# Four attention, recurrent and mixture-of-experts layers over 4×512 tokens

A Trainium2 kernel in raw Bass, and a series of changes to it. Each change is traced through the code, then its result is given.

The kernel keeps the residual of 4×512 tokens in `X` and applies attention layers, a 512-step recurrence and two mixture-of-experts blocks to it. `Queues` collects one instruction list per engine. `op` gives each engine instruction a semaphore increment and returns a token, `dma` does the same in steps of 16, and `_put` turns tokens into waits. PSUM is used as eight banks, and `free[bk]` holds the tokens of the instructions that last read a bank. `attention` and `experts` are generators: the attention loop advances over 64 (batch, head) items, weights trailing row maxima by `lag`, and `load`, `maxima`, `value_group` and the expert steps are spun a step at a time between them. In `experts`, rows are scattered to `xd`, loaded through `XG`, transposed into `XGT`, passed through `HB` and `HT`, stored to `yd` and gathered back into `X`.

## The inputs

The reference program's inputs, by name, type and shape:

~~~text
L0_attn_x: float32 [4, 512, 128]
L0_attn_Wq: float32 [128, 128]
L0_attn_Wk: float32 [128, 128]
L0_attn_Wv: float32 [128, 128]
L0_attn_Wo: float32 [128, 128]
L0_attn_W_down_kv: float32 [128, 32]
L0_attn_W_up_k: float32 [32, 128]
L0_attn_W_up_v: float32 [32, 128]
L0_ffn_U1: float32 [128, 32]
L0_ffn_V1: float32 [32, 512]
L0_ffn_b1: float32 [512]
L0_ffn_U2: float32 [512, 32]
L0_ffn_V2: float32 [32, 128]
L0_ffn_b2: float32 [128]
L1_attn_u: float32 [128]
L1_attn_W: float32 [384, 128]
L1_attn_b: float32 [384]
L1_attn_gamma: float32 [128]
L1_attn_beta: float32 [128]
L1_ffn_w_gate: float32 [352, 128]
L1_ffn_w_up: float32 [352, 128]
L1_ffn_w_down: float32 [128, 352]
L2_attn_basis_q: float32 [32, 128]
L2_attn_phase_q: float32 [128, 32]
L2_attn_amp_q: float32 [128, 32]
L2_attn_basis_k: float32 [32, 128]
L2_attn_phase_k: float32 [128, 32]
L2_attn_amp_k: float32 [128, 32]
L2_attn_basis_v: float32 [32, 128]
L2_attn_phase_v: float32 [128, 32]
L2_attn_amp_v: float32 [128, 32]
L2_attn_basis_o: float32 [32, 128]
L2_attn_phase_o: float32 [128, 32]
L2_attn_amp_o: float32 [128, 32]
L2_ffn_router_w: float32 [128, 32]
L2_ffn_w_gate: float32 [32, 128, 96]
L2_ffn_w_up: float32 [32, 128, 96]
L2_ffn_w_down: float32 [32, 96, 128]
L2_ffn_sh_gate: float32 [128, 256]
L2_ffn_sh_up: float32 [128, 256]
L2_ffn_sh_down: float32 [256, 128]
L2_ffn_sh_gate_w: float32 [128, 1]
L3_attn_wq: float32 [128, 128]
L3_attn_bq: float32 [128]
L3_attn_wk: float32 [128, 128]
L3_attn_bk: float32 [128]
L3_attn_wv: float32 [128, 128]
L3_attn_bv: float32 [128]
L3_attn_wo: float32 [128, 128]
L3_attn_bo: float32 [128]
L3_attn_rot_cos: float32 [512, 4]
L3_attn_rot_sin: float32 [512, 4]
L3_ffn_Wg: float32 [128, 16]
L3_ffn_W1: float32 [16, 128, 256]
L3_ffn_b1: float32 [16, 256]
L3_ffn_W11: float32 [16, 128, 256]
L3_ffn_b11: float32 [16, 256]
L3_ffn_W2: float32 [16, 256, 128]
L3_ffn_b2: float32 [16, 128]
L3_ffn_Ws1: float32 [128, 512]
L3_ffn_bs1: float32 [512]
L3_ffn_Ws11: float32 [128, 512]
L3_ffn_bs11: float32 [512]
L3_ffn_Ws2: float32 [512, 128]
L3_ffn_bs2: float32 [128]
~~~

## The kernel

This version passes the check below. Parts that the changes do not touch are left out, as marked.

~~~python
import numpy as np
from contextlib import ExitStack
import concourse.bass as bass
from concourse import mybir
F32 = mybir.dt.float32
BF16 = mybir.dt.bfloat16
I32 = mybir.dt.int32
ALU = mybir.AluOpType
ACT = mybir.ActivationFunctionType
AX = mybir.AxisListType
NB, S, D = 4, 512, 128
NT = NB * S // 128
H, DH = 16, 8
C0 = 10000.0
MAGIC = 12582912.0
NEG = -3.0e38
CH2 = 26
CH3 = 36
class Queues:
    def __init__(self, nc, ctx):
        self.nc, self.ctx = nc, ctx
        self.names = ("pe", "dve", "act", "pool", "sp")
        self.sem = {n: ctx.enter_context(nc.semaphore("q_" + n)) for n in self.names}
        self.count = {n: 0 for n in self.names}
        self.todo = {n: [] for n in self.names}
        self.seen = {n: {} for n in self.names}
# ... lines 27 to 45 left out
    def _put(self, en, fn, deps, inc):
        waits = self._waits(en, deps)
        def go(e):
            for sem, val in waits:
                e.wait_ge(sem, val)
            ins = fn(e)
            if inc is not None:
                ins.then_inc(*inc)
        self.todo[en].append(go)
    def call(self, en, fn, *deps):
        self.wait_only(en, *deps)
        self.todo[en].append(fn)
    def last(self, en):
        return (en, self.sem[en], self.count[en]) if self.count[en] else None
    def op(self, en, fn, *deps):
        self.count[en] += 1
        self._put(en, fn, deps, (self.sem[en], 1))
        return (en, self.sem[en], self.count[en])
    def quiet(self, en, fn, *deps):
        self._put(en, fn, deps, None)
    def group(self, name):
        return [name, self.ctx.enter_context(self.nc.semaphore("d_" + name)), 0]
    def dma(self, en, grp, out, in_, *deps, **kw):
        grp[2] += 16
        self._put(en, lambda e: e.dma_start(out, in_, **kw), deps, (grp[1], 16))
        return (grp[0], grp[1], grp[2])
    def wait_only(self, en, *deps):
        waits = self._waits(en, deps)
        def go(e):
            for sem, val in waits:
                e.wait_ge(sem, val)
        self.todo[en].append(go)
    def run(self, block):
        @block.tensor
        def _(e):
            for f in self.todo["pe"]:
                f(e)
        @block.vector
        def _(e):
            for f in self.todo["dve"]:
                f(e)
        @block.scalar
        def _(e):
            for f in self.todo["act"]:
                f(e)
        @block.gpsimd
        def _(e):
            for f in self.todo["pool"]:
                f(e)
        @block.sync
        def _(e):
            for f in self.todo["sp"]:
                f(e)
def program(nc, T, out):
    with ExitStack() as ctx:
        build(nc, ctx, T, out)
def build(nc, ctx, T, out):
    q = Queues(nc, ctx)
    def sb(name, shape, dt=F32):
        return ctx.enter_context(nc.sbuf_tensor(name, shape, dt))
    def dve(fn, *deps, chain=True):
        return q.op("dve", fn, *deps, q.last("dve") if chain else None)
    def act(fn, *deps, chain=True):
        return q.op("act", fn, *deps, q.last("act") if chain else None)
    def pool(fn, *deps, chain=True):
        return q.op("pool", fn, *deps, q.last("pool") if chain else None)
    def pe(fn, *deps):
        return q.op("pe", fn, *deps)
    def peq(fn, *deps):
        q.quiet("pe", fn, *deps)
    def mm(o, l, r, st=True, sp=True):
        return lambda e: e.matmul(o, l, r, start=st, stop=sp)
    def copy(en, o, i, *deps, chain=True):
        if en == "act":
            return act(lambda e: e.copy(o, i), *deps, chain=chain)
        if en == "pool":
            return pool(lambda e: e.tensor_copy(o, i), *deps, chain=chain)
        return dve(lambda e: e.tensor_copy(o, i), *deps, chain=chain)
    def tt(o, a, b, op, *deps, chain=True):
        return dve(lambda e: e.tensor_tensor(o, a, b, op), *deps, chain=chain)
    def ts(o, a, s1, s2, op0, op1, *deps, chain=True):
        if op1 is None:
            return dve(lambda e: e.tensor_scalar(o, a, s1, None, op0), *deps, chain=chain)
        return dve(lambda e: e.tensor_scalar(o, a, s1, s2, op0, op1), *deps, chain=chain)
    def stt(o, a, s, b, op0, op1, *deps, chain=True):
        return dve(lambda e: e.scalar_tensor_tensor(out=o, in0=a, scalar=s, in1=b, op0=op0, op1=op1),
                   *deps, chain=chain)
    def actf(o, i, f, *deps, chain=True, **kw):
        return act(lambda e: e.activation(o, i, f, **kw), *deps, chain=chain)
    X = sb("X", [128, NT, D])
    XN = sb("XN", [128, NT, D])
    XT = sb("XT", [128, NB * S])
    YT = XN[:, :, :].rearrange("p n d -> p (n d)")
    RA = sb("RA", [128, 22528])
    RB = sb("RB", [128, 13824])
    PR = [RA[:, 12288 + 2048 * i:12288 + 2048 * i + 2048].rearrange("p (a k) -> p a k", a=4) for i in range(5)]
# ... lines 142 to 146 left out
    QK = sb("QK", [128, 2, 512])
# ... lines 148 to 153 left out
    R = sb("R", [128, 512])
# ... lines 155 to 169 left out
    PS = ctx.enter_context(nc.psum_tensor("PS", [128, 8, 512], F32))
# ... lines 171 to 202 left out
    Y = RB[:, 2048:4096].rearrange("p (u j k) -> p u j k", u=2, j=2)
# ... lines 204 to 210 left out
    d_ones = nc.dram_tensor("d_ones", (3, 4, 512), BF16, kind="Internal").ap()
    t_ones = q.dma("sp", q.group("ones"), d_ones.rearrange("c h t -> (c h t)").rearrange("(p k) -> p k", p=128), oneb[:, 0:48], t_on1)
    NT2, NT3 = 96, 48
    xd = [nc.dram_tensor(f"xd{i}", (n * 128, 128), F32, kind="Internal").ap() for i, n in enumerate((NT2, NT3))]
    yd = [nc.dram_tensor(f"yd{i}", (n * 128, 128), F32, kind="Internal").ap() for i, n in enumerate((NT2, NT3))]
# ... lines 216 to 222 left out
    def stats(src, deps):
        for n in range(NT):
            dve(lambda e, n=n: e.bn_stats(st[:, n, :], src[:, n, :]), deps, chain=False)
        t = q.last("dve")
        for n in range(NT):
            dve(lambda e, n=n: e.bn_aggr(mv[:, n, :], st[:, n, :]), t, chain=False)
        t = ts(sd[:, :], mv[:, :, 1], 1e-5, None, ALU.add, None)
        t = act(lambda e: e.sqrt(sd[:, :], sd[:, :]), t)
        return dve(lambda e: e.reciprocal(rs[:, :], sd[:, :]), t)
    def norm(src, dst, deps):
        t = stats(src, deps)
        toks = []
        for n in range(NT):
            toks.append(ts(dst[:, n, :], src[:, n, :], mv[:, n, 0:1], rs[:, n:n + 1], ALU.subtract, ALU.mult, t, chain=False))
        return toks
    def transpose4(bk, srcs, deps):
        for j, s in enumerate(srcs):
            fn = lambda e, j=j, s=s: e.transpose(bank[bk][0:s.shape[-1], j * 128:j * 128 + s.shape[0]], s, ident[0:s.shape[0], 0:s.shape[0]])
            if j == len(srcs) - 1:
                t = pe(fn, deps, free[bk], t_c)
            else:
                peq(fn, deps, free[bk], t_c)
        return t
    def to_features(src, dst, toks, more=None):
        res = []
        for i in range(4):
            bk = 4 + i
            t = transpose4(bk, [src[:, 4 * i + j, :] for j in range(4)], toks[4 * i:4 * i + 4])
            t = copy("act" if i % 2 else "dve", dst[:, 512 * i:512 * i + 512], bank[bk], t, more, chain=False)
            free[bk] = [t]
            res.append(t)
        return res
    xl = [[] for _ in range(NT)]
    def back_to_x(b, src, dep, bk):
        t = transpose4(bk, [src[:, 128 * j:128 * j + 128] for j in range(4)], [dep])
        xv = X[:, 4 * b:4 * b + 4, :].rearrange("p n d -> p (n d)")
        t2 = tt(xv, bank[bk], xv, ALU.add, t, xl[4 * b:4 * b + 4])
        free[bk] = [t2]
        for j in range(4):
            xl[4 * b + j] = [t2]
        return t, t2
    scr = [nc.dram_tensor(f"scr{i}", (128, 3, 2, 512), BF16, kind="Internal").ap() for i in range(8)]
    scr3 = [nc.dram_tensor(f"scr3{i}", (8, 3, 2, 16, 16, 32), BF16, kind="Internal").ap() for i in range(4)]
    scm = [nc.dram_tensor(f"scm{i}", (3, 4, 512), BF16, kind="Internal").ap() for i in range(32)]
    def split_to_dram(layer, b, toks):
        g1 = q.group(f"s{layer * 4 + b}")
        t = pool(lambda e: e.tensor_copy(parts[:, 0, :, :], QK[:, :, :]), toks)
# ... lines 270 to 279 left out
    g_stk = [q.group(f"k{i}") for i in range(4)]
    def stack(layer, n, t_w, wait_buf):
        b, u = n // 4, n % 4
        g2 = g_stk[u]
        for c in range(9):
            for w in range(2):
                part = c // 3 if w == 0 else c % 3
                if layer < 2:
                    src = scr[layer * 4 + b][32 * u:32 * u + 32, part, w, :].rearrange("(h d) t -> d h t", d=8)
                else:
                    src = scr3[b][:, part, w, 4 * u:4 * u + 4, :, :].rearrange("d h g t -> d h (g t)")
                t_r = q.dma("sp", g2, stk[8 * c:8 * c + 8, u, w, :, :], src, t_w, wait_buf)
        if layer:
            t_r = q.dma("sp", g2, stk[72:75, u, 1, :, :], d_ones, t_ones, wait_buf)
        return t_r
    def spin(g):
        try:
            next(g)
            return True
        except StopIteration:
            return False
    def value_group(st, b, hg, finish):
        t1 = copy("act", OT4[:, :], bank[st["pvb"]], st["pv"], st.get("ot4"), chain=False)
        free[st["pvb"]] = [t1]
        yield
        t = transpose4(7, [OT4[:, 128 * j:128 * j + 128] for j in range(4)], [t1])
        st["ot4"] = t
# ... lines 307 to 313 left out
        if hg < 3:
            return
        yield
        t = transpose4(7, [Otok[:, j, :] for j in range(4)], [t3])
        st["otok"] = t
        if st["layer"] < 3:
            t = copy("act", OTf[:, :], bank[7], t, st.get("otf"), chain=False)
        else:
            t = copy("act", OTf[:, :].rearrange("p (t g) -> p g t", g=16), bank[7].rearrange("p (g t) -> p g t", g=16), t, st.get("otf"), chain=False)
        free[7] = [t]
        yield
        for x in finish(b, t, st):
            yield
    turns = [0]
    def turn():
        turns[0] = 6 - turns[0]
        return turns[0]
    def attention(layer, prep, finish, begin, rate=0.0, moe=None):
        st = {"layer": layer, "pvb": 6 if layer == 0 else 7, "otok": t_zero, "otf": t_tri}
        st_free = {}
        slot_free = [[begin] for _ in range(6)]
        pt_slot = [RB[:, 4096 + 2048 * i:4096 + 2048 * i + 2048].rearrange("p (a k) -> p a k", a=4) for i in range(4)] + PR[3:5]
        p_free = [[begin] for _ in range(3)]
        y_free = [None, None]
# ... lines 338 to 343 left out
        total = 64
        lidx = 0 if layer == 0 else layer - 1
        def unit(n):
            return (n // 4) % 4, n % 4
        def value_matmuls(g, slots):
            b = g // 4
            for kt in range(4):
                for j in range(4):
                    n = 4 * g + j
                    fn = mm(bank[st["pvb"]][32 * j:32 * j + 32, :], Vs[:, b % 2, kt, 9 * (n % 16):9 * (n % 16) + 32], slots(n)[:, kt, :], kt == 0, kt == 3)
                    if kt == 3 and j == 3:
                        t = pe(fn, evac_t[n], vready[b], free[st["pvb"]])
                    else:
# ... lines 357 to 359 left out
            running.append(value_group(st, b, g % 4, finish))
            if layer:
                spin(running[-1])
            return t
        def maxima(g):
# ... lines 365 to 370 left out
            nm_free[g % 3] = t
            yield
            o = bank[7].bitcast(BF16)[0:48, 0:128]
            t = pe(lambda e: e.transpose(o, k, identb[:, :]), t, free[7], t_ib)
# ... lines 375 to 383 left out
        def scores0(n, u):
# ... lines 385 to 389 left out
            src = PS[:, 2 * u:2 * u + 2, :]
            t1 = ts(Y[:, u, :, :], src, C0, -C0, ALU.min, ALU.max, t, y_free[u], chain=False)
            free[2 * u], free[2 * u + 1] = [t1], [t1]
            for j in range(2):
                qt = 2 * u + j
                t2 = dve(lambda e, j=j, qt=qt, u=u: e.tensor_tensor_reduce(
                    out=Y[:, u, j, :], in0=Y[:, u, j, :], in1=Dk[:, qt, :], scale=1.0, scalar=NEG,
                    op0=ALU.mult, op1=ALU.max, accum_out=mx[:, nb, qt:qt + 1]), t1, t_dec, nm_free.get((nb, u)), chain=False)
            st[("y", u)] = ts(nm[:, nb, 2 * u:2 * u + 2], mx[:, nb, 2 * u:2 * u + 2], -1.0, None, ALU.mult, None, t2, chain=False)
            st_free[n // 4] = q.last("pe")
        def exps0(n, u):
            pb, nb = n % 3, n % 4
            for j in range(2):
                qt = 2 * u + j
                t4 = actf(PR[pb][:, qt, :], Y[:, u, j, :], ACT.Exp, st[("y", u)], p_free[pb], chain=False, bias=nm[:, nb, qt:qt + 1])
            exp_t.setdefault(n, []).append(t4)
            y_free[u] = t4
            nm_free[(nb, u)] = t4
# ... lines 408 to 422 left out
        def stage0(n, k):
            for u in range(2):
                if n < total:
                    scores0(n, u)
                if 0 <= k < total:
                    turn0(k, u)
                if n < total:
                    exps0(n, u)
        def rowmax(n, qt):
            u, h = unit(n)
            g = n // 4
            bk = turn()
            t = pe(mm(bank[bk], stk[0:72, u, 0, h, 128 * qt:128 * qt + 128], stk[0:72, u, 1, h, :]), ready[n // 4], free[bk])
            c = 4 * (n % 4) + qt
            t = dve(lambda e: e.tensor_reduce(nmx[:, g % 3, c:c + 1], bank[bk], AX.X, ALU.max, negate=True),
                    t, nm_free.get(g % 3), chain=False)
            free[bk] = [t]
            st["nm"] = t
            if n % 4 == 3 and qt == 3:
                loading.append(maxima(g))
        def weights(n, kt):
            u, h = unit(n)
            bk = 1 + 4 * (kt % 2)
            t = pe(mm(bank[bk], stk[0:75, u, 1, h, 128 * kt:128 * kt + 128], stk[0:75, u, 0, h, :]), m_ready[n // 4], free[bk])
            t = actf(PR[n % 5][:, kt, :], bank[bk], ACT.Exp, t, slot_free[n % 5], chain=False)
            free[bk] = [t]
            evac_t.setdefault(n, []).append(t)
            st_free[n // 4] = q.last("pe")
        def stage2(n, k):
            for i in range(4):
                if n < total:
                    rowmax(n, i)
                if 0 <= k < total:
                    weights(k, i)
                advance(rate)
        def advance(n):
            st["credit"] += n
            while st["credit"] >= 1.0:
                st["credit"] -= 1.0
                for m in moe:
                    spin(m)
        def load(b):
            old = st.get("tw")
            for x in prep(b, st):
                if st.get("tw") is not old:
                    written[b] = st["tw"]
                yield
            written[b] = st["tw"]
            vready[b] = st["tv"]
        lag = 2 if layer == 0 else 8
        nslot = 6 if layer == 0 else 5
        slots = (lambda n: pt_slot[n % 6]) if layer == 0 else (lambda n: PR[n % 5])
        st["credit"] = 0.0
        for x in load(0):
            pass
        ready[0] = stack(lidx, 0, written[0], list(begin))
        yield
        for n in range(total + lag + 2):
            k = n - lag
            if n < total:
                if n % 16 == max(1, lag - 2) and n // 16 + 1 < 4:
                    loading.append(load(n // 16 + 1))
                u = n // 4 + 1
                if n % 4 == 0 and u < 16:
                    ready[u] = stack(lidx, u, written[u // 4], [st_free.get(u - 4), begin])
            (stage0 if layer == 0 else stage2)(n, k)
            if k >= 4 and k % 4 == 0 and k <= total:
                t = value_matmuls(k // 4 - 1, slots)
                for j in range(4):
                    slot_free[(k - 4 + j) % nslot] = [t]
            for gs in (loading, running):
                for g in list(gs):
                    if not spin(g):
                        gs.remove(g)
        while running:
            for g in list(running):
                if not spin(g):
                    running.remove(g)
        for m in moe or ():
            while spin(m):
                pass
    tn = norm(X, XN, [t_x])
    xt = to_features(XN, XT, tn)
    t_wkv = tt(W4[:, 1, :], W4[:, 1, :], W4[:, 2, :], ALU.add, t_c)
    def bs(b):
        return slice(512 * b, 512 * b + 512)
    Hb = PR[0]
    small = R
    th = None
    tprev = None
    for b in range(4):
        t = pe(mm(bank[0][0:32, :], U1, XT[:, bs(b)]), xt[b], t_w0, free[0])
        tp = copy("dve", R[0:32, :], bank[0][0:32, :], t, tprev)
        free[0] = [tp]
        hg = []
        for c in range(4):
            t = pe(mm(bank[1 + c % 2], V1[:, 128 * c:128 * c + 128], R[0:32, :]), tp, free[1 + c % 2])
            t = actf(Hb[:, c, :], bank[1 + c % 2], ACT.Gelu_apprx_tanh, t, th, bias=b1c[:, c:c + 1])
            free[1 + c % 2] = [t]
            hg.append(t)
        tprev = q.last("pe")
        for c in range(4):
            th = pe(mm(bank[3][0:32, :], U2[:, c, :], Hb[:, c, :], c == 0, c == 3), hg[c], free[3])
        t = copy("dve", R[32:64, :], bank[3][0:32, :], th, tprev)
        free[3] = [t]
        t2 = copy("dve", OT4[0:32, :], R[32:64, :], t, tprev)
        t = pe(mm(bank[0], V2, OT4[0:32, :]), t2, free[0])
        tprev = t
        t = ts(YT[:, bs(b)], bank[0], b2c, None, ALU.add, None, t, xt)
        free[0] = [t]
    y0 = t
    def prep0(b, st):
        buf, w_v = b % 2, st.get(("v", b % 2))
        sc = float(np.float32(1.0) / (np.sqrt(np.float32(128.0)) + np.float32(1e-8)))
        t = pe(mm(bank[7], W4[:, 0, :], XT[:, bs(b)]), xt[b], t_c, free[7])
        t1 = act(lambda e: e.mul(QK[:, 0, :], bank[7], sc), t, st.get("qk"))
        free[7] = [t1]
        yield
        t = pe(mm(bank[7], W4[:, 1, :], XT[:, bs(b)]), t_wkv, free[7])
        t2 = copy("act", R[:, :], bank[7], t, st.get("r"), tprev)
        free[7] = [t2]
        yield
        t = pe(mm(bank[7][0:32, :], wdn, R[:, :]), t2, t_w0, free[7])
        st["r"] = t
        t2 = copy("act", lat, bank[7][0:32, :], t, st.get("lat"))
        free[7] = [t2]
        yield
        t = pe(mm(bank[7], Wuk, lat), t2, free[7])
        t3 = copy("act", QK[:, 1, :], bank[7], t)
        free[7] = [t3]
        tq, st["tw"] = split_to_dram(0, b, [t1, t3, st.get("parts")])
        st["qk"], st["parts"] = tq, st["tw"]
        yield
        for j in range(4):
            t = pe(mm(bank[7][:, 128 * j:128 * j + 128], lat[:, 128 * j:128 * j + 128], Wuv), free[7])
# ... lines 558 to 563 left out
    def finish0(b, dep, state):
        t = pe(mm(bank[7], W4[:, 3, :], OTf[:, :]), dep, free[7])
        state["otf"] = t
        t = tt(fin[:, :], bank[7], YT[:, bs(b)], ALU.add, t, state.get("fin"))
        free[7] = [t]
        yield
        t, t2 = back_to_x(b, fin, t, 7)
        state["fin"] = t
        xdone.append(t2)
# ... lines 573 to 586 left out
    t_w1 = q.dma("sp", g_w1, bl1, T["L1_attn_b"].rearrange("(c p) -> p c", p=128), allow_slow_non_contiguous=True)
    wg_r = RB[:, 0:384].rearrange("p (c k) -> p c k", c=3)
    wu_r = RB[:, 384:768].rearrange("p (c k) -> p c k", c=3)
    wd_r = RB[:, 768:1120]
    wgT = RB[:, 1152:1504]
    wuT = RB[:, 1504:1856]
    wdT = RB[:, 1856:2240].rearrange("p (c k) -> p c k", c=3)
    qs = RB[:, 2304:2304 + 128]
    qv = RB[:, 2560:2560 + 2048]
    qm = RB[:, 4608:4608 + 2048]
    xq = RB[:, 6656:6656 + 2048].rearrange("p (n d) -> p n d", n=16)
    hq = RB[:, 8704:8704 + 704].rearrange("p (u k) -> p u k", u=2)
    hT = RB[:, 9408:9408 + 1536].rearrange("p (c t) -> p c t", c=3)
    hs = RB[:, 10944:10944 + 704].rearrange("p (u k) -> p u k", u=2)
    xqT = RB[:, 11648:11648 + 2048]
    g_w1f = q.group("w1f")
    tz = pool(lambda e: e.memset(RB[:, 0:768], 0.0), dve_end0, act_end0, pe_end0)
    for r, n in ((wg_r, "w_gate"), (wu_r, "w_up")):
        for c in range(3):
# ... lines 606 to 609 left out
    XM = RA[:, 16640:18688].rearrange("p (n d) -> p n d", n=16)
    tn2 = norm(XN, XM, [tn, pe_end0])
    xt2 = []
    for i in range(4):
        bk = 4 + i
        t = transpose4(bk, [XM[:, 4 * i + j, :] for j in range(4)], tn2[4 * i:4 * i + 4])
        t = ts(XT[:, bs(i)], bank[bk], gam, bet, ALU.mult, ALU.add, t, t_w1)
        free[bk] = [t]
        xt2.append(t)
# ... lines 619 to 626 left out
    SC = RA[:, 16400:16432].rearrange("p (u k) -> p u k", u=2)
    sg = RA[:, 18688:19200]
    a0 = RA[:, 16432:16436]
    for b in range(4):
        for c in range(3):
            t = pe(mm(bank[c], WT1[:, c, :], XT[:, bs(b)]), t_wt1, xt2[b], free[c])
            if c == 0:
                t1 = ts(D1[:, 0:511, b, 3], bank[0][:, 1:512], bl1[:, 0:1], -1.0, ALU.add, ALU.mult, t, tz1)
                t1 = ts(a0[:, b:b + 1], bank[0][:, 0:1], bl1[:, 0:1], None, ALU.add, None)
                free[0] = [t1]
            elif c == 1:
# ... lines 638 to 647 left out
    for t_ in range(S):
        sc = SC[:, t_ % 2, :]
        t1 = dve(lambda e, t_=t_, sc=sc: e.tensor_tensor_scan(
            sc, RA[:, 16 * t_:16 * t_ + 16], RA[:, 8192 + 16 * t_:8192 + 16 * t_ + 16], 0.0, ALU.mult, ALU.subtract),
            ta, tcp, t_in, chain=False)
        sv = sc.rearrange("p (b e) -> p b e", e=4)
        if t_ + 1 < S:
            ta = actf(D1[:, t_ + 1, :, 1:3], sv[:, :, 3:4].broadcast_to([128, 4, 2]), ACT.Tanh, t1, chain=False)
# ... lines 656 to 744 left out
    TWO_PI = 2.0 * np.pi
# ... lines 746 to 811 left out
    IDX = RA[:, 8192:8256].bitcast(I32).rearrange("p (n j) -> p n j", j=4)
    WJ = RA[:, 8256:8320].rearrange("p (n j) -> p n j", j=4)
    TE = RA[0:1, 8320:8416].bitcast(I32)
    SG = RA[:, 8416:8432]
    XG = RA[:, 8448:9216].rearrange("p (u t k) -> p u t k", u=3, t=2)
    XGT = RA[:, 9216:9472].rearrange("p (u k) -> p u k", u=2)
    HB = RA[:, 9472:9984].rearrange("p (u k) -> p u k", u=2)
    HT = RA[:, 9984:10496].rearrange("p (u c k) -> p u c k", u=2, c=2)
    YO = RA[:, 10496:10880].rearrange("p (u k) -> p u k", u=3)
    BI = RA[0:54, 10880:11136].bitcast(BF16)
    SELB = RA[0:54, 11136:12288].bitcast(BF16)
    LG = RA[:, 12288:14336]
    RT = RA[0:33, 14336:14848]
    VS = RA[:, 14848:15360]
    EQ = RA[:, 15360:15872]
    MB = RA[:, 15872:16128].bitcast(BF16)
    MC = RA[:, 16128:16416].bitcast(BF16)
    CN = RA[:, 16416:16544].rearrange("p (u e) -> p u e", u=4)
    CM = RA[0:1, 16640:19712]
    V8 = RA[:, 19712:19840].rearrange("p (n e) -> p n e", n=16)
    def routing(ne, k, w, ncol, ntile, wdeps, xt, prior, extra):
        L = LG[:, 0:16 * 40].rearrange("p (n e) -> p n e", n=16)
        E = LG[:, 640:640 + 16 * 36].rearrange("p (n e) -> p n e", n=16)
        M = LG[:, 1280:1280 + 16 * 40].rearrange("p (n e) -> p n e", n=16)
# ... lines 836 to 861 left out
        for n in range(16):
            t = tt(mc[:, ne * (n + 1):ne * (n + 2)], mc[:, ne * n:ne * (n + 1)], mb[:, ne * n:ne * (n + 1)], ALU.add)
        pe(mm(bank[2][:, 0:16 * ne], trib[:, :], mb, True, False), t, t_tri, free[2])
        t_r = pe(mm(bank[2][:, 0:16 * ne], oneb[:, :], mc[:, 0:16 * ne], False, True), t_on1)
        t = pe(mm(bank[3][:, 0:ne], oneb[:, :], mc[:, 16 * ne:17 * ne]), free[3])
        til, inc, bas_, on_ = [CN[:, i, 0:ne] for i in range(4)]
        t = ts(til, bank[3][:, 0:ne], 1.0 / 128.0, 0.49609375, ALU.mult, ALU.add, t)
        free[3] = [t]
        ts(til, til, MAGIC, None, ALU.add, None)
        ts(til, til, MAGIC, None, ALU.subtract, None)
        dve(lambda e: e.memset(on_, 1.0))
        dve(lambda e: e.tensor_tensor_scan(inc, on_, til, 0.0, ALU.mult, ALU.add))
        tt(bas_, inc, til, ALU.subtract)
        ts(bas_, bas_, 128.0, 1.0, ALU.mult, ALU.add)
        vs = VS[:, 0:16 * ne].rearrange("p (n e) -> p n e", e=ne)
        t = tt(vs, bank[2][:, 0:16 * ne].rearrange("p (n e) -> p n e", e=ne), bas_.unsqueeze(1).broadcast_to([128, 16, ne]), ALU.add, t_r)
        free[2] = [t]
        t = tt(vs, vs, m3, ALU.mult)
        for n in range(16):
            dve(lambda e, n=n: e.max(V8[:, n, :], vs[:, n, :]), t, chain=False)
        ts(EQ[:, 0:16 * k].rearrange("p (n j) -> p n j", j=k), V8[:, :, 0:k], -1.0, None, ALU.add, None)
        t_ix = copy("dve", IDX[:, :, 0:k], EQ[:, 0:16 * k].rearrange("p (n j) -> p n j", j=k))
        cm = CM[:, 0:ntile * ne].rearrange("p (i e) -> p i e", e=ne)
        tt(cm, irow[0:1, 0:ntile].unsqueeze(2).broadcast_to([1, ntile, ne]), inc[0:1, :].unsqueeze(1).broadcast_to([1, ntile, ne]), ALU.is_ge)
        dve(lambda e: e.tensor_reduce(EQ[0:1, 0:ntile], cm, AX.X, ALU.add))
        ts(EQ[0:1, 0:ntile], EQ[0:1, 0:ntile], float(ne - 1), None, ALU.min, None)
        t_te = copy("dve", TE[:, 0:ntile], EQ[0:1, 0:ntile])
        ev = E[:, :, 0:ne]
        tt(ev, ev, m3, ALU.mult, t_e)
        dve(lambda e: e.tensor_reduce(sd[:, :], ev, AX.X, ALU.add))
        dve(lambda e: e.reciprocal(rs[:, :], sd[:, :]))
        t_w = tt(ev, ev, rs[:, :].unsqueeze(2).broadcast_to([128, 16, ne]), ALU.mult)
        eq = EQ[:, 0:16 * ne].rearrange("p (n e) -> p n e", e=ne)
        for j in range(k):
            tt(eq, vs, V8[:, :, j:j + 1].broadcast_to([128, 16, ne]), ALU.is_equal)
            tt(eq, eq, ev, ALU.mult)
            dve(lambda e, j=j: e.tensor_reduce(WJ[:, :, j], eq, AX.X, ALU.add))
        t = ts(WJ[:, :, 0:k], WJ[:, :, 0:k], 0.5, None, ALU.mult, None)
        if extra is not None:
            for i in range(4):
# ... lines 902 to 908 left out
                xv = X[:, 4 * i:4 * i + 4, :].rearrange("p n d -> p (n d)")
                t3 = tt(xv, bank[4], xv, ALU.add, t3, xl[4 * i:4 * i + 4])
                free[4] = [t3]
                for j in range(4):
                    xl[4 * i + j] = [t3]
        return [t_ix, t_te, t]
    beg3 = [pe1, act1, dve1, t_wt2, t_wt2b]
# ... lines 916 to 939 left out
    d_b3 = nc.dram_tensor("d_b3", (3, 18, 512), BF16, kind="Internal").ap()
# ... lines 941 to 950 left out
    t_w3a = q.dma("sp", g_w3a, rsn, T["L3_attn_rot_sin"][511:512, :].broadcast_to([128, 4]))
    g_sc = q.group("sc")
    g_xg = [q.group(f"xg{i}") for i in range(3)]
    g_yo = [q.group(f"yo{i}") for i in range(3)]
    g_ga = [q.group(f"ga{i}") for i in range(6)]
    def scatter(d, n, j, *deps):
        g_sc[2] += 16
        q._put("pool", lambda e: e.indirect_dma_start(d, bass.IndirectOffsetOnAxis(ap=IDX[:, n, j:j + 1], axis=0), XN[:, n, :], None),
               deps, (g_sc[1], 16))
        return (g_sc[0], g_sc[1], g_sc[2])
    def gather(g, o, d, n, j, *deps):
        g[2] += 16
        q._put("pool", lambda e: e.indirect_dma_start(o, None, d, bass.IndirectOffsetOnAxis(ap=IDX[:, n, j:j + 1], axis=0)),
               deps, (g[1], 16))
        return (g[0], g[1], g[2])
    def experts(lx, k, ntile, nexp, ff, dn0, shared, gate, bias, t_r, deps, after):
        t_ix, t_te, t_wj = t_r
        nsh = len(shared)
        items = shared + list(range(ntile))
        xg_free, xgt_free, hb_free, ht_free, yo_free = [None] * 3, [None] * 2, [None] * 2, [None] * 2, [None] * 3
        xg_t, xgt_t, hb_t, vals = {}, {}, {}, {}
        sc = [(n, j) for n in range(16) for j in range(k)]
        t_sc = [None]
        stores = []
        def rows(r):
            if r < ntile:
                u = r // 2 % 3
                xg_t[r] = xg_t[r + 1] = q.dma("sp", g_xg[u], XG[:, u, :, :], xd[lx][128 * r:128 * r + 256, :].rearrange("(t p) d -> p t d", p=128), t_sc[0], xg_free[u])
        def turned(i):
            if i >= len(items) or i < nsh:
                return
            r = i - nsh
            u = r // 2 % 3
            def offsets(e):
                v = nc.values_load(TE[0:1, r:r + 1], engines=[mybir.EngineType.PE], min_val=0, max_val=nexp - 1,
                                   skip_runtime_bounds_check_because="a count of experts, cut to the last one on the chip")
                vals[i] = (e.snap(v * (2 * ff)), e.snap(v * (128 * ((ff + 127) // 128)) + dn0), e.snap(v * 128) if bias is not None else None)
            q.call("pe", offsets, t_te)
            t = pe(lambda e: e.transpose(bank[2][:, 0:128], XG[:, u, r % 2, :], ident[:, :]), xg_t[r], free[2])
            xg_free[u] = t
            xgt_t[i] = copy("act", XGT[:, i % 2, :], bank[2][:, 0:128], t, xgt_free[i % 2], chain=False)
            free[2] = [xgt_t[i]]
        def hidden(i):
            if i >= len(items):
                return
            bk = 3 + i % 2
            if i < nsh:
                n, wgu, f, be = items[i][0], items[i][1], items[i][2], items[i][4]
                lhs = XT[:, 128 * n:128 * n + 128]
                t = pe(mm(bank[bk][:, 0:2 * f], lhs, wgu, True, bias is None), deps, free[bk])
                if bias is not None:
                    t = pe(mm(bank[bk][:, 0:2 * f], SELB[:, 128 * be:128 * be + 128], BI[:, :], False, True))
            else:
                f = ff
                lhs = XGT[:, i % 2, :]
                t = pe(lambda e: e.matmul(bank[bk][:, 0:2 * f], lhs, RB[:, bass.ds(vals[i][0], 2 * f)], start=True, stop=bias is None),
                       deps, xgt_t[i], free[bk])
                if bias is not None:
                    t = pe(lambda e: e.matmul(bank[bk][:, 0:2 * f], SELB[:, bass.ds(vals[i][2], 128)], BI[:, :], start=False, stop=True))
                xgt_free[i % 2] = t
            h = HB[:, i % 2, 0:f]
            t1 = actf(h, bank[bk][:, 0:f], ACT.Tanh, t, hb_free[i % 2], chain=False, scale=0.5)
            t2 = stt(h, h, 1.0, bank[bk][:, 0:f], ALU.add, ALU.mult, t1, chain=False)
            t2 = tt(h, h, bank[bk][:, f:2 * f], ALU.mult, t2, chain=False)
            free[bk] = [t1, t2]
            hb_t[i] = t2
        def hturned(i):
            f = items[i][2] if i < nsh else ff
            m = min(f, 128)
            for c in range(0, f, 128):
                fn = lambda e, c=c: e.transpose(bank[2][0:m, c:c + 128], HB[:, i % 2, c:c + m], ident[:, :])
                t = pe(fn, hb_t[i], free[2])
            hb_free[i % 2] = t
            nc_ = (f + 127) // 128
            t = copy("act", HT[0:m, i % 2, 0:nc_, :], bank[2][0:m, 0:128 * nc_].rearrange("p (c k) -> p c k", k=128), t, ht_free[i % 2], chain=False)
            free[2] = [t]
            hb_t[i] = t
        def down(i):
            f = items[i][2] if i < nsh else ff
            m = min(f, 128)
            nc_ = (f + 127) // 128
            for c in range(nc_):
                if i < nsh:
                    fn = mm(bank[3 + i % 2][:, 0:128], HT[0:m, i % 2, c, :], items[i][3][c], c == 0, c == nc_ - 1)
                else:
                    def fn(e, c=c):
                        return e.matmul(bank[3 + i % 2][:, 0:128], HT[0:m, i % 2, c, :], RB[0:m, bass.ds(vals[i][1] + 128 * c, 128)], start=c == 0, stop=c == nc_ - 1)
                t = pe(fn, hb_t[i], free[3 + i % 2])
            ht_free[i % 2] = t
            if i < nsh:
                n = items[i][0]
                t = stt(X[:, n, :], bank[3 + i % 2][:, 0:128], gate(n), X[:, n, :], ALU.mult, ALU.add, t, xl[n], chain=False)
                xl[n] = [t]
            else:
                r = i - nsh
                t = copy("dve", YO[:, i % 3, :], bank[3 + i % 2][:, 0:128], t, yo_free[i % 3], chain=False)
                yo_free[i % 3] = q.dma("sp", g_yo[i % 3], yd[lx][128 * r:128 * r + 128, :], YO[:, i % 3, :], t)
            free[3 + i % 2] = [t]
        hidden(0)
        yield
        for i in range(len(items)):
            left = nsh - 5 - i
            for _ in range(-(-len(sc) // left) if left > 0 else len(sc)):
                t_sc[0] = scatter(xd[lx], *sc.pop(0), t_ix, t_zero, deps)
            r = i - nsh + 4
            if r >= 0 and r % 2 == 0:
                rows(r)
            hturned(i)
            yield
            hidden(i + 1)
            yield
            turned(i + 2)
            yield
            down(i)
            yield
        after(q.last("pe"))
        bufs = [XG[:, i, 0, :] for i in range(3)] + [YO[:, i, :] for i in range(3)]
        buf_free = [[xg_free, yo_free]] * 6
        n_ = 0
        for n in range(16):
            for j in range(k):
                u = n_ % 6
                t = gather(g_ga[u], bufs[u], yd[lx], n, j, buf_free[u])
                t = stt(X[:, n, :], bufs[u], WJ[:, n, j:j + 1], X[:, n, :], ALU.mult, ALU.add, t, t_wj, xl[n], chain=False)
                xl[n] = [t]
                buf_free[u] = t
                n_ += 1
                yield
    w3gu = RB[:, 0:9216].rearrange("p (e i) -> p e i", e=18)
    w3d = RB[:, 9216:13824].rearrange("p (c k) -> p c k", k=128)
    g_w3 = q.group("w3")
    w3_t = []
    def load_w3(t):
        for i, (n, shn) in enumerate((("W1", "Ws1"), ("W11", "Ws11"))):
            q.dma("sp", g_w3, w3gu[:, 16:18, 256 * i:256 * i + 256], T["L3_ffn_" + shn].rearrange("h (s i) -> h s i", s=2), t)
            q.dma("sp", g_w3, w3gu[:, 0:16, 256 * i:256 * i + 256], T["L3_ffn_" + n].rearrange("e h i -> h e i"), t)
        q.dma("sp", g_w3, w3d[:, 32:36, :], T["L3_ffn_Ws2"].rearrange("(c p) h -> p c h", p=128), t)
        w3_t.append(q.dma("sp", g_w3, w3d[:, 0:32, :], T["L3_ffn_W2"].rearrange("e i h -> (e i) h").rearrange("(c p) h -> p c h", p=128), t))
    for n in range(16):
        xl[n] = [tn[n]]
    t_r = routing(32, 4, rw, 33, NT2, [t_w2a], xt, [pe1], None)
    shared2 = [(n, s2gu, 256, [s2d[:, c, :] for c in range(2)], None) for n in range(16)]
    moe2 = experts(0, 4, NT2, 32, 96, 6656, shared2, lambda n: SG[:, n:n + 1], None, t_r, [t_w2, xt, tn], lambda t: load_w3(t))
    begin2.extend(q.last(n) for n in ("pe", "dve", "act", "pool"))
    beside2.append(moe2)
    for _ in att2:
        pass
    pe2 = q.last("pe")
    pe2b, act2b, dve2b = q.last("pe"), q.last("act"), q.last("dve")
    tn = norm(X, XN, [xl])
    xt = to_features(XN, XT, tn)
    wT3 = wT[:, 256:512].rearrange("p (c k) -> p c k", c=2)
    wr3 = wT[:, 0:256].rearrange("p (c k) -> p c k", c=2)
    rtm = RA[:, 22272:22528]
    br3 = row1[:, 512:768]
    ones = R[0:1, :]
    t_on = pool(lambda e: e.memset(ones, 1.0), pe2b)
# ... lines 1108 to 1111 left out
    def rope(dst, src, np_):
# ... lines 1113 to 1122 left out
        tt(d4[:, :, :, 1], re, sb_, ALU.mult)
        return tt(d4[:, :, :, 1], d4[:, :, :, 1], t4, ALU.add)
    rope(wT[:, 0:256], fin[:, 0:256], 128)
    t_wr = rope(br3, brow[:, 0:256], 1)
    t_bs = tt(bo_, bo_, bs2_, ALU.add)
    def prep3(b, st):
        buf, w_v = b % 2, st.get(("v", b % 2))
        t1 = None
        for w in range(2):
            peq(mm(bank[7], wr3[:, w, :], XT[:, bs(b)], True, False), xt[b], t_wr, t_on, free[7])
            t = pe(mm(bank[7], br3[:, 128 * w:128 * w + 128], ones[:, :], False, True))
            sc = 1.0 / float(np.float32(np.sqrt(8))) if w == 0 else 1.0
            t1 = act(lambda e, w=w, sc=sc: e.mul(QK[:, w, :], bank[7], sc), t, st.get("qk"))
            free[7] = [t1]
            yield
        tq, st["tw"] = split_to_dram(2, b, [t1, st.get("parts")])
        st["qk"], st["parts"] = tq, st["tw"]
        yield
        for j in range(4):
            peq(mm(bank[7][:, 128 * j:128 * j + 128], XT[:, 512 * b + 128 * j:512 * b + 128 * j + 128], wT3[:, 0, :], True, False), free[7])
# ... lines 1143 to 1152 left out
    def finish3(b, dep, state):
        t = pe(mm(bank[7], wT3[:, 1, :], OTf[:, :]), dep, free[7])
        state["otf"] = t
        t = copy("act", fin[:, :], bank[7], t, state.get("fin"))
        free[7] = [t]
        yield
        t, t2 = back_to_x(b, fin, t, 7)
        state["fin"] = t
        x3.append(t2)
# ... lines 1162 to 1164 left out
    for n in range(16):
        xl[n] = [tn[n]]
    t_r = routing(16, 2, wg3, 16, NT3, [t_w3a], xt, [pe2b, t_sl], (b2w, ones[:, 0:128], bo_, [t_on, t_bs]))
    shared3 = [(n, w3gu[:, 16 + s_, :], 256, [w3d[:, 32 + 2 * s_ + c, :] for c in range(2)], 16 + s_) for n in range(16) for s_ in range(2)]
# ... lines 1169 to 1171 left out
    for _ in att3:
        pass
    return store(q, nc, ctx, out, X, [xl])
def store(q, nc, ctx, out, X, deps):
    g = q.group("out")
    t = q.dma("sp", g, out.rearrange("b s d -> (b s) d").rearrange("(n p) d -> p n d", p=128), X[:, :, :], deps)
    q.wait_only("sp", t)
    block = ctx.enter_context(nc.Block())
    q.run(block)
_INS = ['L0_attn_x', 'L0_attn_Wq', 'L0_attn_Wk', 'L0_attn_Wv', 'L0_attn_Wo', 'L0_attn_W_down_kv', 'L0_attn_W_up_k',
# ... lines 1182 to 1190 left out
def constants():
    i = np.arange(S, dtype=np.float32)
    decay = np.exp(np.float32(-0.01 * 0.01) * np.abs(i[:, None] - i[None, :])).astype(np.float32)
    sel3 = (np.arange(18 * 128)[None, :] // 128 == np.arange(54)[:, None] % 18).astype(np.float32)
    tri = np.triu(np.ones((128, 128), np.float32), 1)
    iota = np.arange(96, dtype=np.float32)[None, :]
    return {"k_ident": np.eye(128, dtype=np.float32), "k_decay": decay, "k_tri": tri, "k_iota": iota, "k_sel3": sel3}
def kernel(**inputs):
# ... lines 1199 to 1204 left out
    for name in _INS:
        a = _np.ascontiguousarray(inputs[name])
        arrays[f"in_{name}"] = a
        args[name] = nc.dram_tensor(f"in_{name}", a.shape, _mybir.dt.from_np(a.dtype), kind="ExternalInput").ap()
    for name, a in constants().items():
        arrays[name] = a
        args[name] = nc.dram_tensor(name, a.shape, _mybir.dt.from_np(a.dtype), kind="ExternalInput").ap()
    o = nc.dram_tensor("out_0", (NB, S, D), _mybir.dt.float32, kind="ExternalOutput").ap()
# ... lines 1213 to 1216 left out
~~~

## The check

Each version is built for the chip and then run in the instruction-level simulator with its race detector on. The run must end, and the outputs must be finite and agree with the reference within bounds. A version can fail by a data race (a PSUM bank conflict among them), a semaphore race, a deadlock, NaN or inf, wrong values, a read of memory that it has not written, or a refusal by the build. The simulator fills memory that was never written with NaN and refuses most reads of bytes that still belong to an earlier tile.

## Change 1, to the kernel above

~~~diff
--- before.py
+++ after.py
@@ -1031,21 +1031,21 @@
             nc_ = (f + 127) // 128
             for c in range(nc_):
                 if i < nsh:
-                    fn = mm(bank[3 + i % 2][:, 0:128], HT[0:m, i % 2, c, :], items[i][3][c], c == 0, c == nc_ - 1)
+                    fn = mm(bank[2][:, 0:128], HT[0:m, i % 2, c, :], items[i][3][c], c == 0, c == nc_ - 1)
                 else:
                     def fn(e, c=c):
-                        return e.matmul(bank[3 + i % 2][:, 0:128], HT[0:m, i % 2, c, :], RB[0:m, bass.ds(vals[i][1] + 128 * c, 128)], start=c == 0, stop=c == nc_ - 1)
-                t = pe(fn, hb_t[i], free[3 + i % 2])
+                        return e.matmul(bank[2][:, 0:128], HT[0:m, i % 2, c, :], RB[0:m, bass.ds(vals[i][1] + 128 * c, 128)], start=c == 0, stop=c == nc_ - 1)
+                t = pe(fn, hb_t[i], free[2])
             ht_free[i % 2] = t
             if i < nsh:
                 n = items[i][0]
-                t = stt(X[:, n, :], bank[3 + i % 2][:, 0:128], gate(n), X[:, n, :], ALU.mult, ALU.add, t, xl[n], chain=False)
+                t = stt(X[:, n, :], bank[2][:, 0:128], gate(n), X[:, n, :], ALU.mult, ALU.add, t, xl[n], chain=False)
                 xl[n] = [t]
             else:
                 r = i - nsh
-                t = copy("dve", YO[:, i % 3, :], bank[3 + i % 2][:, 0:128], t, yo_free[i % 3], chain=False)
+                t = copy("dve", YO[:, i % 3, :], bank[2][:, 0:128], t, yo_free[i % 3], chain=False)
                 yo_free[i % 3] = q.dma("sp", g_yo[i % 3], yd[lx][128 * r:128 * r + 128, :], YO[:, i % 3, :], t)
-            free[3 + i % 2] = [t]
+            free[2] = [t]
         hidden(0)
         yield
         for i in range(len(items)):
~~~

In experts, the down projection now accumulates in bank[2], which hturned and turned also use, instead of bank[3 + i % 2], and its evacuation is recorded in free[2]. Two things are to be checked: whether every writer of bank[2] waits through free[2] for the previous contents to be read out, and whether the t1 and t2 recorded by hidden alone suffice to guard bank[3 + i % 2].

Inside `experts`, bank[2] now has three writers: the transposes of `hturned(i)`, the transpose of `turned(i + 2)` and the matmuls of `down(i)`, queued on the PE in that order. Each passes `free[2]` to `pe` and then replaces it with its reader's token: the ACT copy into `HT`, the ACT copy into `XGT`, or the DVE `stt` into X or `copy` into `YO`. When `turned` returns early, `free[2]` still names the `HT` copy. `down` assigns `free[2] = [t]` after its loop over c, so both accumulating matmuls wait on the earlier reader. No writer starts over unread data.

For bank[3 + i % 2], `hidden` is the one writer left in `experts`. Three instructions read it: the Tanh `t1`, the `stt` that waits on `t1`, and the `tt` that waits on that `stt` and returns the final `t2`. Completion of `t2` therefore implies all three, and `hidden(i + 2)` waits on `free[bk] = [t1, t2]`. Every token belongs to an operation queued earlier, so these waits form no circle.

Verdict: it passes the check.

Result: the version passed the check.

## Change 2, on top of change 1

~~~diff
--- before.py
+++ after.py
@@ -1049,17 +1049,18 @@
         hidden(0)
         yield
         for i in range(len(items)):
-            left = nsh - 5 - i
-            for _ in range(-(-len(sc) // left) if left > 0 else len(sc)):
+            for _ in range(-(-len(sc) // max(1, nsh - 3 - i)) if i < nsh - 3 else len(sc)):
                 t_sc[0] = scatter(xd[lx], *sc.pop(0), t_ix, t_zero, deps)
-            r = i - nsh + 4
+            r = i - nsh + 2
+            if r == 0:
+                rows(0)
             if r >= 0 and r % 2 == 0:
-                rows(r)
-            hturned(i)
+                rows(r + 2)
+            turned(i + 1)
             yield
             hidden(i + 1)
             yield
-            turned(i + 2)
+            hturned(i)
             yield
             down(i)
             yield
~~~

The loop of experts now runs turned(i + 1), hidden(i + 1), hturned(i), down(i), and the scatters and the rows loads follow a new schedule. Two things are to be checked: whether every scatter into xd is issued before rows(0) takes t_sc[0], and whether each item's vals, XGT half and HB half are set before their readers and not overwritten until those readers finish.

The first call has `nsh` 16 and 64 pairs in `sc`: iterations 0 to 11 issue 5 scatters each and iteration 12 the last 4. The second has `nsh` 32 and 32 pairs: 2 in each of iterations 0 to 2, then 1 in each of 3 to 28. `rows(0)` runs at i = nsh - 2, which is 14 or 30. `t_sc[0]` is then the last token, and since `g_sc[2]` grows by 16 per scatter, its value is the full total: every row has landed.

`turned(i + 1)` queues `offsets` on the PE ahead of `hidden(i + 1)`, and `vals` is keyed by item, so `down` finds its own entry an iteration later. The `XGT` copy waits on `xgt_free[i % 2]` of its own item, set by `hidden(i - 1)`. `hidden(i + 1)` writes its `HB` half after `hb_free` from `hturned(i - 1)`. `hturned(i)` reads the other half, waiting on `hb_t[i]`, and refills `HT` after `down(i - 2)`. Each half is filled before its reader and kept until that reader ends.

Verdict: it passes the check.

Result: the version passed the check.

## Change 3, on top of change 2

~~~diff
--- before.py
+++ after.py
@@ -1060,7 +1060,7 @@
             yield
             hidden(i + 1)
             yield
-            hturned(i)
+            turned(i + 2)
             yield
             down(i)
             yield
~~~

In the loop of experts, the call between hidden(i + 1) and down(i) becomes turned(i + 2) instead of hturned(i), and turned(i + 1) stays above. Two things are to be checked: whether vals and the XGT half that hidden reads belong to its own item, and whether the HT half that down(i) reads has been filled from HB for item i.

Item i + 2 is now turned twice, by `turned(i + 2)` in iteration i and by `turned(i + 1)` one iteration later. Both calls load the same `TE[0:1, r:r + 1]` into the same key of `vals` and transpose the same `XG` row block. The `XGT` copy waits on `xgt_free` from `hidden(i)`, queued an iteration before, and `hidden(i + 1)` reads the other half. `hidden(i + 2)` waits on the second copy's token, so its offsets and operand are its own.

`hturned` is local to `experts`, and the loop now has no call of it. It is the function there that copies into `HT[0:m, i % 2, 0:nc_, :]` and puts that copy's token in `hb_t[i]`. So `down(i)` waits on `t2` of `hidden(i)`, which concerns `HB`, and multiplies whatever `HT` holds. `HT` is `RA[:, 9984:10496]`, columns the recurrence's scan read for `t_` 112 to 143. Products of that old data go into `X[:, n, :]` for all 16 n, and into `yd`, from which more are gathered into `X`, the tensor stored as the output.

Verdict: it gives wrong values.

Result: the version gave wrong values.

~~~text
output 0 (4, 512, 128): relative error 7.162e-01 (under 2e-2 is asked for); farthest at (0, 458, 42): 5.012575626373291 for 33.99396896362305
~~~

## Change 4, to the kernel above

~~~diff
--- before.py
+++ after.py
@@ -473,14 +473,16 @@
         nslot = 6 if layer == 0 else 5
         slots = (lambda n: pt_slot[n % 6]) if layer == 0 else (lambda n: PR[n % 5])
         st["credit"] = 0.0
+        st["n"] = 0
         for x in load(0):
             pass
         ready[0] = stack(lidx, 0, written[0], list(begin))
         yield
         for n in range(total + lag + 2):
             k = n - lag
+            st["n"] = n
             if n < total:
-                if n % 16 == max(1, lag - 2) and n // 16 + 1 < 4:
+                if n % 16 == 1 and n // 16 + 1 < 4:
                     loading.append(load(n // 16 + 1))
                 u = n // 4 + 1
                 if n % 4 == 0 and u < 16:
~~~

In attention, every layer now starts load for the next batch at n % 16 == 1, with lag unchanged, and the loop index is stored in st["n"]. Two things are to be checked: whether prep rewrites Vs[:, b % 2] only after the last value_matmuls of batch b - 2 has read it, and whether QK and parts are rewritten only after the previous batch's split_to_dram has finished with them.

Take layer 3 and b = 3. `load(3)` is appended at n = 33 and spun once at the end of each iteration. `prep3` has three yields before its value products, so Q, K and the split take n = 33, 34 and 35. At n = 36 it issues `wT3[:, 0, :]` against batch 3's `XT`, for `Vs[:, 1]`, the half that batch 1 uses. With `lag` 8, `value_matmuls(7)`, heads 12 to 15 of batch 1, runs when k = 32, at n = 40. The guard `w_v` is read at n = 33, after the call for group 5, so it cannot name group 7.

Both sides use bank[7] through `free[7]`, so batch 3's values land first and group 7 multiplies batch 1's weights by them. Batch 0 loses its last heads to batch 2 likewise.

`QK` is written after `st.get("qk")`, and `parts` after `st.get("parts")`. Both tokens come from the preceding batch's `split_to_dram`, queued at n = 19, so that place holds. The wrong head outputs still reach `X` through `finish3`.

Verdict: it gives wrong values.

Result: the version gave wrong values.

~~~text
output 0 (4, 512, 128): relative error 1.265e-01 (under 2e-2 is asked for); farthest at (1, 10, 109): 8.233893394470215 for -6.718023300170898
~~~
